# A change to a kernel

A Trainium2 kernel in raw Bass. Each change is traced through the code before it is run; then its result is given, and at the end why.

## The inputs

From the reference program:

~~~python
kernel_name = 'mk_adj_resnorm_d1_adj_r2_7bb461'
_drawn_inputs = setup_inputs
def setup_inputs(seed: int=0):
    np.random.seed(seed)
    _w = jnp.asarray
    def _rec_inputs():
        import jax
        import jax.numpy as jnp
        _gk = jax.random.key(seed)
        x = 7.22e-05 + 1 * jax.random.normal(jax.random.fold_in(_gk, 1), (16, 512, 512), jnp.float32)
        _w = (1.0 + jnp.arange(512, dtype=jnp.float32)) ** (-0.5)
        _w = _w / _w.mean()
        _pij = jnp.clip(0.0078125 * _w[:, None] * _w[None, :], 0.0, 1.0)
        _a = jax.random.uniform(jax.random.fold_in(_gk, 2), (512, 512)) < _pij
        _a = jnp.logical_or(_a, jnp.eye(512, dtype=bool))
        _af = _a.astype(jnp.float32)
        adj = _af
        return (x, adj)
    x, adj = _rec_inputs()
    def _L0_gnn_setup():
        import jax, jax.numpy as jnp
        import numpy as np
        EPS = 1e-08
        def _row_stochastic_causal(A, causal_mask):
            A = A * causal_mask
            deg = jnp.maximum(A.sum(axis=-1, keepdims=True), EPS)
            return A / deg
        key = jax.random.key(seed)
        k = jax.random.split(key, 5)
        B, N, D = (4, 1024, 512)
        s = 1.0 / np.sqrt(D)
        h = jax.random.normal(k[0], (B, N, D), dtype=jnp.float32)
        W_lang = jax.random.normal(k[1], (D, D), dtype=jnp.float32) * s
        W_grav = jax.random.normal(k[2], (D, D), dtype=jnp.float32) * s
        W_V = jax.random.normal(k[3], (D, D), dtype=jnp.float32) * s
        W_O = jax.random.normal(k[4], (D, D), dtype=jnp.float32) * s
        causal_mask = jnp.tril(jnp.ones((N, N), dtype=jnp.float32))
        gate_logit = jnp.zeros((), jnp.float32)
        log_sigma = jnp.zeros((), jnp.float32)
        return {'h': h, 'causal_mask': causal_mask, 'W_lang': W_lang, 'W_grav': W_grav, 'W_V': W_V, 'W_O': W_O, 'gate_logit': gate_logit, 'log_sigma': log_sigma}
    _L0_gnn_all = _L0_gnn_setup()
    _L0_gnn_in = {k: v for k, v in _L0_gnn_all.items() if k in ('W_lang', 'W_grav', 'W_V', 'W_O', 'gate_logit', 'log_sigma')}
    del _L0_gnn_all
    return {'x': x, 'adj': adj, 'L0_gnn_W_lang': _L0_gnn_in['W_lang'], 'L0_gnn_W_grav': _L0_gnn_in['W_grav'], 'L0_gnn_W_V': _L0_gnn_in['W_V'], 'L0_gnn_W_O': _L0_gnn_in['W_O'], 'L0_gnn_gate_logit': _L0_gnn_in['gate_logit'], 'L0_gnn_log_sigma': _L0_gnn_in['log_sigma']}
def setup_inputs(seed=0):
    import zlib
    import numpy as np
    out = dict(_drawn_inputs(seed))
    spreads = {}
    factors = {}
    for name, (base, spread) in spreads.items():
        noise = np.random.default_rng([zlib.crc32(name.encode()), seed]).standard_normal(out[name].shape)
        drawn = base * np.exp(spread * noise) if base else spread * noise
        out[name] = jnp.asarray(drawn.astype(out[name].dtype))
    for name, factor in factors.items():
        out[name] = (out[name] * factor).astype(out[name].dtype)
    return out
~~~

## The kernel

This version passes the check below. Parts that the changes do not touch are left out, as marked.

~~~python
from contextlib import ExitStack
import concourse.bass as bass
from concourse import mybir
ALU = mybir.AluOpType
ACT = mybir.ActivationFunctionType
F32 = mybir.dt.float32
F32R = mybir.dt.float32r
P = 128
EPS_DEG = 1e-8
EPS_NORM = 1e-8
EPS_LN = 1e-5
RING = 4
Q = 32
WARM_UP = 10
G_BLOCKS = [(0, 1, 2), (1, 2, 3), (2, 3), (0, 3)]
OFF_BLOCKS = [(i, j) for i in range(4) for j in G_BLOCKS[i] if j != i]
START = [(kind, k) for k in range(4) for kind in ("xT", "wgT")] + [("wlT", k) for k in range(4)]
PROLOGUE = ([("zg", k) for k in range(4)] + [("zl", k) for k in range(3)] + [("wvo", k) for k in range(4)]
            + [("zl", 3)] + [("u", k) for k in range(4)])
BATCH = ([("zg", 1, 0), ("hsq", 0, 0), ("zg", 1, 1), ("zg", 1, 2), ("zg", 1, 3), ("zl", 1, 0), ("r", 0, 0),
          ("zl", 1, 1), ("zl", 1, 2), ("zl", 1, 3), ("u", 1, 0), ("u", 1, 1), ("u", 1, 2), ("u", 1, 3)]
         + [("out", 0, i) for i in range(4)])
LAST = (BATCH[:10]
        + [("u", 1, 0), ("kT", 0, 0), ("kT", 0, 1), ("out", 0, 0), ("hsq", 1, 0), ("kT", 0, 2), ("kT", 0, 3),
           ("out", 0, 1), ("out", 0, 2), ("r", 1, 0), ("u", 1, 1), ("u", 1, 2), ("u", 1, 3), ("kT", 1, 0),
           ("out", 0, 3), ("kT", 1, 1), ("out", 1, 0), ("kT", 1, 2), ("out", 1, 1), ("kT", 1, 3), ("out", 1, 2),
           ("out", 1, 3)])
SPLIT = ("zg", "zl", "u", "kT")
def splits(tiles):
    return [t for t in tiles if t[0] in SPLIT]
class Stream:
# ... lines 32 to 35 left out
    def number(self, name):
        return self.tiles + self.place[name]
    def upto(self, name):
        return self.tiles + (self.place[name] + 1)
    def split_upto(self, name):
        return self.split + (self.place_split[name] + 1)
    def bank(self, name):
        return (self.first + self.place[name]) % RING
def graph_attention(nc, x, adj, w_lang, w_grav, w_v, w_o, gate_logit, log_sigma, out):
    B, N, D = x.shape
    T = N // P
    QN = P // Q
    assert N == D == 4 * P and B >= 4 and B % 2 == 0
    n_pro = len(PROLOGUE)
# ... lines 50 to 56 left out
    with ExitStack() as ctx:
        def sb(name, shape, dt=F32):
            return ctx.enter_context(nc.sbuf_tensor(name, shape, dt))
        def sem(name):
            return ctx.enter_context(nc.semaphore(name))
# ... lines 62 to 64 left out
        xT, zg, zl, kT = hi_lo("xT"), hi_lo("zg"), hi_lo("zl"), hi_lo("kT")
# ... lines 66 to 77 left out
        hsq = sb("hsq", [P, T])
        nsq = sb("nsq", [P, T])
# ... lines 80 to 100 left out
        g_bank = [ctx.enter_context(nc.psum_tensor(f"g_bank{i}", [P, N], F32)) for i in range(T)]
        ring = [ctx.enter_context(nc.psum_tensor(f"ring{i}", [P, N], F32)) for i in range(RING)]
# ... lines 103 to 110 left out
        neg_half_ready, scalar_exps, scalar_step = sem("neg_half_ready"), sem("scalar_exps"), sem("scalar_step")
        wv_hi, wv_split = sem("wv_hi"), sem("wv_split")
        table_loaded = sem("table_loaded")
        whole_transposed, whole_hi, whole_split = sem("whole_transposed"), sem("whole_hi"), sem("whole_split")
        stream_ready, hi_written, evacuated = sem("stream_ready"), sem("hi_written"), sem("evacuated")
        gg_rows, gg_diag, gg_off, gg_full = sem("gg_rows"), sem("gg_diag"), sem("gg_off"), sem("gg_full")
        gl_rows, gl_diag, gl_off, gl_full = sem("gl_rows"), sem("gl_diag"), sem("gl_off"), sem("gl_full")
        r_clamped, r_ready, mask_r_ready = sem("r_clamped"), sem("r_ready"), sem("mask_r_ready")
        first_mask_r_ready = sem("first_mask_r_ready")
        hsq_widened, r_widened = sem("hsq_widened"), sem("r_widened")
        exp_arg, exp_done, ag_masked, ag_scaled = sem("exp_arg"), sem("exp_done"), sem("ag_masked"), sem("ag_scaled")
        al_masked, k_ready = sem("al_masked"), sem("k_ready")
        deg_step = sem("deg_step")
        DEG_G, DEG_ALL = 3, 7
# ... lines 125 to 131 left out
        k_turned = nc.dram_tensor("k_turned", [T, P, N], F32).ap()
# ... lines 133 to 135 left out
        off_turned = nc.dram_tensor("off_turned", [2, P, len(OFF_BLOCKS) * P], F32).ap()
        off_by_part = off_turned.rearrange("g (b j) (d r) -> g d j b r", j=Q, d=QN)
        off_wide = off[:, :, :].rearrange("p s n -> p (s n)")
        block = ctx.enter_context(nc.Block())
        def all_batches(engine, batch, last_two):
            per, per_split = len(BATCH), len(splits(BATCH))
            with engine.Fori(0, (B - 2) // 2) as pair:
                for parity in range(2):
                    b = pair * 2 + parity
                    batch(b, parity, Stream(BATCH, b * per + n_pro, b * per_split + n_pro, parity * per % RING))
            b = B - 2
            last_two(b, Stream(LAST, b * per + n_pro, b * per_split + n_pro, 0))
        @block.sync
        def _(sp):
            def load_blocks(tile, blocks, loaded):
                for a in range(QN):
                    sp.dma_start(tile[a * Q:(a + 1) * Q, :, :].rearrange("j k (c i) -> j k c i", i=Q),
                                 blocks[a]).then_inc(loaded, 16)
            def store_rows(b, rows=y):
                for i in range(T):
                    sp.wait_ge(y_done, b * T + (i + 1))
                    sp.dma_start(out_rows[b][i], rows[:, i, :]).then_inc(stored, 16)
            def load_residual(b):
                sp.wait_ge(stored, b * (16 * T))
                sp.dma_start(y[:, :, :], x_rows[b]).then_inc(y_loaded, 16)
            for k in range(T):
                sp.dma_start(y[:, :, k * P:(k + 1) * P], x_rows[0][:, :, k * P:(k + 1) * P])\
                    .then_inc(x0_loaded[k], 16)
            sp.dma_start(wl_nat[:, :, :], natural(w_lang)).then_inc(wl_loaded, 16)
            sp.dma_start(wv_nat[:, :, :], natural(w_v)).then_inc(wv_loaded, 16)
            load_blocks(wo_blocks, w_o_blocks, wo_loaded)
            sp.dma_start(gate_in, gate_logit.to_broadcast([P, 1])).then_inc(scalars_loaded, 16)
            sp.dma_start(sig_in, log_sigma.to_broadcast([P, 1])).then_inc(scalars_loaded, 16)
            sp.dma_start(mask[:, :, :], natural(adj)).then_inc(adj_loaded, 16)
            sp.wait_ge(wv_split, T)
            load_blocks(xb, x_blocks[1], xb_loaded)
            def turn_off(which, b, rows_done):
                g = ("g", "l").index(which)
                sp.wait_ge(rows_done, b * T + T)
                sp.dma_start(off_turned[g], off_wide).then_inc(off_stored, 16)
                sp.wait_ge(off_stored, b * 32 + (g + 1) * 16)
                for d in range(QN):
                    sp.dma_start(off_wide[d * Q:(d + 1) * Q, :].rearrange("j (b r) -> j b r", b=QN),
                                 off_by_part[g, d]).then_inc(off_loaded, 16)
            def turn_k(b):
                for i in range(T):
                    sp.wait_ge(k_blocks, b * T + (i + 1))
                    sp.dma_start(k_turned[i], ag[:, i, :]).then_inc(k_stored[i], 16)
                    if i:
                        fetch_k(b, i - 1)
                fetch_k(b, T - 1)
            def fetch_k(b, i):
                sp.wait_ge(k_stored[i], b * 16 + 16)
                for d in range(QN):
                    sp.dma_start(al[d * Q:(d + 1) * Q, i, :].rearrange("j (b r) -> j b r", b=QN),
                                 k_by_part[i, d]).then_inc(k_loaded[i], 16)
            def load_x(b):
                sp.wait_ge(whole_transposed, b * T)
                load_blocks(xb, x_blocks[b], xb_loaded)
            def turns(b, residual=True):
                turn_off("g", b, gg_off)
                if residual:
                    load_residual(b)
                turn_off("l", b, gl_off)
                turn_k(b)
            def batch(b):
                load_x(b + 3)
                store_rows(b)
                turns(b + 1)
            def last_two(b, stream):
                sp.wait_ge(whole_transposed, b * T + 2 * T)
                sp.dma_start(y_last[:, :, :], x_rows[b + 1]).then_inc(y_last_loaded, 16)
                store_rows(b)
                store_rows(b + 1, y_last)
            load_x(2)
            turns(0, residual=False)
            with sp.Fori(0, B - 3) as step:
                batch(step)
            store_rows(B - 3)
            load_residual(B - 2)
            last_two(B - 2, None)
            sp.wait_ge(stored, 16 * T * B)
        @block.tensor
        def _(pe):
            def claim_bank(n):
                if not isinstance(n, int) or n >= RING:
                    pe.wait_ge(evacuated, n - (RING - 1))
            def transposed(bank, blocks):
                for j, blk in enumerate(blocks):
# ... lines 225 to 231 left out
            def product(psum, left, right):
                for k in range(T):
                    last = product_step(psum, left, right, k)
                return last
            def column_block(pair, i):
                return lambda k: tuple(t[:, k, i * P:(i + 1) * P] for t in pair)
            def whole_row(pair):
                return lambda k: tuple(t[:, k, :] for t in pair)
            def project(bank, kind, i):
                if kind == "zg":
                    last = product(bank[:, :], column_block(wgT, i), whole_row(xT))
                elif kind == "zl":
                    last = product(bank[:, :], column_block(wlT, i), whole_row(xT))
                else:
                    last = product(bank[:, :], column_block(xT, i), whole_row(wvo))
                last.then_inc(stream_ready, 1)
# ... lines 248 to 305 left out
            class Steps:
# ... lines 307 to 311 left out
                def gram_g(self, db, row_tiles=range(T)):
                    for i in row_tiles:
                        gram_row(zg, i, gg_rows)
                def gram_l(self, db):
                    for i in range(T):
                        pe.wait_ge(exp_arg, (self.b + db) * T + (i + 1))
                        gram_row(zl, i, gl_rows)
# ... lines 319 to 322 left out
                def hsq_as_rows(self, db):
                    pe.wait_ge(hsq_widened, (self.b + db) + 1)
                    self.column_as_rows("hsq", db, hsq_wide)
# ... lines 326 to 328 left out
                def r_as_rows(self, db):
                    pe.wait_ge(r_widened, (self.b + db) + 1)
                    self.column_as_rows("r", db, r_wide)
                def column_as_rows(self, kind, db, wide):
                    bank = self.begin((kind, db, 0))
                    nc.tensor.transpose(bank[:, 0:P], wide[:, :, :].rearrange("p s t -> p (s t)"), ident[:, :])\
                        .then_inc(stream_ready, 1)
                def project(self, kind, i):
                    bank = self.begin((kind, 1, i))
                    if (kind, i) == ("zg", 0):
                        pe.wait_ge(whole_split, self.b * T + 2 * T)
                    project(bank, kind, i)
                def transpose_k(self, db, i):
                    bank = self.begin(("kT", db, i))
                    pe.wait_ge(k_ready, (self.b + db) * T + (i + 1))
                    transposed(bank, [al[:, i, j * P:(j + 1) * P] for j in range(T)]).then_inc(stream_ready, 1)
                def aggregate(self, db, i, parity, by_dma=False):
                    bank = self.begin(("out", db, i))
                    if by_dma:
                        pe.wait_ge(kT_split, self.b * T + (i + 1))
                    else:
                        pe.wait_ge(evacuated, self.stream.upto(("kT", db, i)))
                    kT_i = [t[:, i, :].rearrange("p (k n) -> p k n", n=P) for t in kT]
                    product(bank[:, :], lambda k: tuple(t[:, k, :] for t in kT_i), whole_row(u[parity]))\
                        .then_inc(stream_ready, 1)
            def batch(b, parity, stream):
                s = Steps(b, stream)
                s.gram_g(0)
                s.project("zg", 0)
                s.hsq_as_rows(0)
                for i in range(1, T):
                    s.project("zg", i)
                s.gram_l(0)
                s.project("zl", 0)
                s.r_as_rows(0)
                for i in range(1, T):
                    s.project("zl", i)
                for i in range(T):
                    s.project("u", i)
                for i in range(T):
                    s.aggregate(0, i, parity, by_dma=True)
            def last_two(b, stream):
                s = Steps(b, stream)
                s.gram_g(0)
                s.project("zg", 0)
                s.mirror_g(0)
                for i in range(1, T):
                    s.project("zg", i)
                s.gram_l(0)
                s.project("zl", 0)
                s.mirror_l(0)
                s.r_as_rows(0)
                for i in range(1, T):
                    s.project("zl", i)
                s.project("u", 0)
                pe.wait_ge(evacuated, stream.upto(("zg", 1, T - 1)))
                pe.wait_ge(al_masked, b * T + T)
                s.gram_g(1, range(T - 1))
                s.transpose_k(0, 0)
                s.gram_g(1, [T - 1])
                s.transpose_k(0, 1)
                s.aggregate(0, 0, 0)
                s.mirror_g(1)
                s.transpose_k(0, 2)
                s.transpose_k(0, 3)
                s.aggregate(0, 1, 0)
                s.gram_l(1)
                s.aggregate(0, 2, 0)
                s.r_as_rows(1)
                s.mirror_l(1)
                s.project("u", 1)
                s.project("u", 2)
                s.project("u", 3)
                s.transpose_k(1, 0)
                s.aggregate(0, 3, 0)
                s.transpose_k(1, 1)
                pe.wait_ge(evacuated, stream.upto(("u", 1, T - 1)))
                for i in range(T):
                    s.aggregate(1, i, 1)
                    if i + 2 < T:
                        s.transpose_k(1, i + 2)
            all_batches(pe, batch, last_two)
        @block.scalar
        def _(act):
# ... lines 413 to 442 left out
            class Steps:
                def __init__(self, b, stream):
                    self.b, self.stream = b, stream
                def hi(self, kind, db, i, pair):
                    name = (kind, db, i)
                    split_hi(ring[self.stream.bank(name)], self.stream.upto(name), pair, i)
                def hi_k(self, i):
                    act.wait_ge(k_loaded[i], self.b * (16 * QN) + 16 * QN)
                    nc.scalar.activation(kT[0][:, i, :].rearrange("p (k b i) -> p k b i", k=T, i=Q),
                                         al[:, i, :].rearrange("p (b k i) -> p k b i", k=T, i=Q), ACT.Copy)\
                        .then_inc(kT_hi_written, 1)
                def copy_off(self, db, diag_read, done, row_tiles=range(T)):
                    for i in row_tiles:
                        mine = [s for s, (a, _) in enumerate(OFF_BLOCKS) if a == i]
                        j0 = OFF_BLOCKS[mine[0]][1]
                        act.wait_ge(diag_read, (self.b + db) * T + (i + 1))
                        nc.scalar.activation(off[:, mine[0]:mine[-1] + 1, :],
                                             g_bank[i][:, j0 * P:(j0 + len(mine)) * P]
                                             .rearrange("p (c n) -> p c n", n=P), ACT.Copy).then_inc(done, 1)
                def copy_mirrors(self, which, done):
                    act.wait_ge(off_loaded, self.b * (32 * QN) + (16 * QN) * (("g", "l").index(which) + 1))
                    mirrored = off_wide.rearrange("p (b s i) -> p s b i", b=QN, i=Q)
                    for j in (1, 2, 3, 0):
                        mine = [s for s, (_, c) in enumerate(OFF_BLOCKS) if c == j]
                        i0 = OFF_BLOCKS[mine[0]][0]
                        last = nc.scalar.activation(
                            g_bank[j][:, i0 * P:(i0 + len(mine)) * P].rearrange("p (s b i) -> p s b i", b=QN, i=Q),
                            mirrored[:, mine[0]:mine[-1] + 1, :, :], ACT.Copy)
                    last.then_inc(done, 1)
                def widen(self, db, ready, count, col, wide, done):
                    act.wait_ge(ready, count)
                    nc.scalar.activation(wide[:, :, :], col[:, :].unsqueeze(1).to_broadcast([P, P // T, T]),
                                         ACT.Copy).then_inc(done, 1)
                def widen_hsq(self, db):
                    self.widen(db, gg_diag, (self.b + db) * T + T, hsq, hsq_wide, hsq_widened)
                def widen_r(self, db):
                    self.widen(db, r_ready, (self.b + db) + 1, r, r_wide, r_widened)
                def exp(self, db, i):
                    act.wait_ge(exp_arg, (self.b + db) * T + (i + 1))
                    nc.scalar.activation(ag[:, i, :], ag[:, i, :], ACT.Exp, scale=inv_sigma2).then_inc(exp_done, 1)
                def scale_ag(self, db):
                    act.wait_ge(deg_step, (self.b + db) * DEG_ALL + DEG_G)
                    for i in range(T):
                        nc.scalar.activation(ag[:, i, :], ag[:, i, :], ACT.Copy, scale=scale_g[:, i:i + 1])\
                            .then_inc(ag_scaled, 1)
            def until_zl(s, by_dma=False):
                if not by_dma:
                    s.copy_off(0, gg_diag, gg_off)
                s.widen_hsq(0)
                s.hi("zg", 1, 0, zg)
                if by_dma:
                    s.copy_mirrors("g", gg_full)
                s.hi("zg", 1, 1, zg)
                s.exp(0, 0)
                s.exp(0, 1)
                s.exp(0, 2)
                s.hi("zg", 1, 2, zg)
                s.exp(0, 3)
                s.hi("zg", 1, 3, zg)
                if not by_dma:
                    s.copy_off(0, gl_diag, gl_off)
                s.widen_r(0)
                s.hi("zl", 1, 0, zl)
                if by_dma:
                    s.copy_mirrors("l", gl_full)
                s.hi("zl", 1, 1, zl)
                s.scale_ag(0)
                s.hi("zl", 1, 2, zl)
                s.hi("zl", 1, 3, zl)
            def batch(b, parity, stream):
                s = Steps(b, stream)
                until_zl(s, by_dma=True)
                for i in range(3):
                    s.hi("u", 1, i, u[1 - parity])
                s.hi_k(0)
                s.hi("u", 1, 3, u[1 - parity])
                s.hi_k(1)
                for k in range(T):
                    whole_hi_part(b + 2, k, xT)
                    if k + 2 < T:
                        s.hi_k(k + 2)
            def last_two(b, stream):
                s = Steps(b, stream)
                until_zl(s)
                s.hi("u", 1, 0, u[1])
                s.copy_off(1, gg_diag, gg_off, range(T - 1))
                s.hi("kT", 0, 0, kT)
                s.copy_off(1, gg_diag, gg_off, [T - 1])
                s.widen_hsq(1)
                s.hi("kT", 0, 1, kT)
                s.hi("kT", 0, 2, kT)
                s.hi("kT", 0, 3, kT)
                for i in range(T):
                    s.exp(1, i)
                s.copy_off(1, gl_diag, gl_off)
                s.widen_r(1)
                s.scale_ag(1)
                s.hi("u", 1, 1, u[1])
                s.hi("u", 1, 2, u[1])
                s.hi("u", 1, 3, u[1])
                s.hi("kT", 1, 0, kT)
                for i in range(1, T):
                    s.hi("kT", 1, i, kT)
            all_batches(act, batch, last_two)
        @block.vector
        def _(dve):
# ... lines 549 to 562 left out
            def x_transpose(b, k):
                if k == 0:
                    dve.wait_ge(xb_loaded, b * (16 * QN))
                whole_transpose(b, k, xb)
# ... lines 567 to 601 left out
            class Steps:
                def __init__(self, b, stream):
                    self.b, self.stream = b, stream
                def rows(self, db, i):
                    return (self.b + db) * T + (i + 1)
                def lo(self, kind, db, i, pair):
                    name = (kind, db, i)
                    split_lo(ring[self.stream.bank(name)], self.stream.split_upto(name), pair, i)
                def diagonals(self, db, rows_done, factor, col, done, row_tiles=range(T), turned=None):
                    for i in row_tiles:
                        dve.wait_ge(rows_done, self.rows(db, i))
                        nc.vector.scalar_tensor_tensor(
                            out=diag_out[:, i, :], in0=g_bank[i][:, i * P:(i + 1) * P], scalar=factor,
                            in1=ident[:, :], op0=ALU.mult, op1=ALU.mult, accum_out=col[:, i:i + 1])\
                            .then_inc(done, 1)
                        if turned is not None:
                            mine = [s for s, (a, _) in enumerate(OFF_BLOCKS) if a == i]
                            j0 = OFF_BLOCKS[mine[0]][1]
                            nc.vector.transpose(
                                off_wide.rearrange("p (d s i) -> p s d i", d=QN, i=Q)[:, mine[0]:mine[-1] + 1],
                                g_bank[i][:, j0 * P:(j0 + len(mine)) * P]).then_inc(turned, 1)
                def repeat_row(self, kind, db):
                    bank = ring[self.stream.bank((kind, db, 0))]
                    dve.wait_ge(stream_ready, self.stream.upto((kind, db, 0)))
                    nc.vector.memset(wait_carrier[:, ("hsq", "r").index(kind)], 0.0)
                    for t in range(T):
                        last = nc.vector.stream_shuffle(row[:, t * P:(t + 1) * P], bank[:, 0:P], [t] * Q)
                    last.then_inc(evacuated, 1)
                def exponent(self, db, i):
                    nc.vector.scalar_tensor_tensor(
                        out=ag[:, i, :], in0=g_bank[i][:, :], scalar=hsq[:, i:i + 1], in1=row[:, :],
                        op0=ALU.subtract, op1=ALU.subtract).then_inc(exp_arg, 1)
                def exponents_row(self, db):
                    self.repeat_row("hsq", db)
                    self.exponents_full(db)
                def exponents_full(self, db):
                    dve.wait_ge(gg_full, (self.b + db) + 1)
                    dve.wait_ge(evacuated, self.stream.upto(("hsq", db, 0)))
                def mask_ag(self, db, i):
                    dve.wait_ge(exp_done, self.rows(db, i))
                    nc.vector.scalar_tensor_tensor(
                        out=ag[:, i, :], in0=ag[:, i, :], scalar=1.0, in1=mask[:, i, :],
                        op0=ALU.min, op1=ALU.mult, accum_out=sum_g[:, i:i + 1]).then_inc(ag_masked, 1)
                def scale_of_ag(self, db):
                    dve.wait_ge(ag_masked, self.rows(db, T - 1))
                    step = (self.b + db) * DEG_ALL
                    nc.vector.tensor_scalar_max(deg[:, 0, :], sum_g[:, :], EPS_DEG).then_inc(deg_step, 1)
                    dve.wait_ge(deg_step, step + 1)
                    nc.vector.reciprocal(deg[:, 1, :], deg[:, 0, :]).then_inc(deg_step, 1)
                    dve.wait_ge(deg_step, step + 2)
                    nc.vector.tensor_scalar_mul(scale_g[:, :], deg[:, 1, :], w_g).then_inc(deg_step, 1)
                def clamp_norms(self, db):
                    dve.wait_ge(gl_diag, self.rows(db, T - 1))
                    nc.vector.tensor_scalar_max(nsq_max[:, :], nsq[:, :], EPS_NORM * EPS_NORM)\
                        .then_inc(r_clamped, 1)
                def scale_first_mask(self, db):
                    dve.wait_ge(evacuated, self.stream.upto(("r", db, 0)))
                    nc.vector.tensor_tensor(mask_r[:, 0, :], mask[:, 0, :], row[:, :], ALU.mult)\
                        .then_inc(first_mask_r_ready, 1)
                def mask_al(self, db, i):
                    if i == 0:
                        dve.wait_ge(gl_full, (self.b + db) + 1)
                    if db == 0:
                        dve.wait_ge(mask_r_ready, self.rows(0, i))
                    elif i == 0:
                        dve.wait_ge(first_mask_r_ready, 1)
                    else:
                        dve.wait_ge(mask_r_ready, (self.b + db) * T + i)
                    nc.vector.scalar_tensor_tensor(
                        out=al[:, i, :], in0=g_bank[i][:, :], scalar=0.0, in1=mask_r[:, i, :],
                        op0=ALU.max, op1=ALU.mult, accum_out=sum_l[:, i:i + 1]).then_inc(al_masked, 1)
                def scale_of_al(self, db, first=0, end=T, earlier=0):
                    dve.wait_ge(al_masked, self.rows(db, end - 1))
                    step = (self.b + db) * DEG_ALL + (earlier * (DEG_ALL - DEG_G))
                    c = slice(first, end)
                    nc.vector.tensor_tensor(deg[:, 2, c], sum_l[:, c], r[:, c], ALU.mult).then_inc(deg_step, 1)
                    dve.wait_ge(deg_step, step + 4)
                    nc.vector.tensor_scalar_max(deg[:, 3, c], deg[:, 2, c], EPS_DEG).then_inc(deg_step, 1)
                    dve.wait_ge(deg_step, step + 5)
                    nc.vector.reciprocal(deg[:, 4, c], deg[:, 3, c]).then_inc(deg_step, 1)
                    dve.wait_ge(deg_step, step + 6)
                    nc.vector.scalar_tensor_tensor(out=scale_l[:, c], in0=deg[:, 4, c], scalar=w_l, in1=r[:, c],
                                                   op0=ALU.mult, op1=ALU.mult).then_inc(deg_step, 1)
                    dve.wait_ge(deg_step, step + 7)
                def combine(self, db, i):
                    dve.wait_ge(ag_scaled, self.rows(db, i))
                    nc.vector.scalar_tensor_tensor(
                        out=al[:, i, :], in0=al[:, i, :], scalar=scale_l[:, i:i + 1], in1=ag[:, i, :],
                        op0=ALU.mult, op1=ALU.add).then_inc(k_ready, 1)
                def turn_k(self, i):
                    dve.wait_ge(k_ready, self.rows(0, i))
                    nc.vector.transpose(ag[:, i, :].rearrange("p (d k i) -> p k d i", d=QN, i=Q), al[:, i, :])\
                        .then_inc(k_blocks, 1)
                def lo_k(self, i):
                    dve.wait_ge(kT_hi_written, self.rows(0, i))
                    nc.vector.tensor_tensor(kT[1][:, i, :].rearrange("p (k b i) -> p k b i", k=T, i=Q),
                                            al[:, i, :].rearrange("p (b k i) -> p k b i", k=T, i=Q),
                                            kT[0][:, i, :].bitcast(F32).rearrange("p (k b i) -> p k b i", k=T, i=Q),
                                            ALU.subtract).then_inc(kT_split, 1)
                def y(self, db):
                    return y_last if db else y
                def residual(self, db, i):
                    name, y_b = ("out", db, i), self.y(db)
                    if i == 0:
                        if db:
                            dve.wait_ge(y_last_loaded, 16)
                        else:
                            dve.wait_ge(y_loaded, self.b * 16)
                    dve.wait_ge(stream_ready, self.stream.upto(name))
                    nc.vector.tensor_tensor(y_b[:, i, :], ring[self.stream.bank(name)][:, :], y_b[:, i, :], ALU.add)\
                        .then_inc(evacuated, 1)
                def row_sums(self, db, i):
                    y_b = self.y(db)
                    dve.wait_ge(evacuated, self.stream.upto(("out", db, i)))
                    nc.vector.bn_stats(bn[:, i, :], y_b[:, i, :]).then_inc(bn_written, 1)
                def statistics(self, db, i):
                    dve.wait_ge(mask_ready, 1)
                    dve.wait_ge(bn_written, self.rows(db, i))
                    nc.vector.bn_aggr(mv[:, i, :], bn[:, i, :]).then_inc(moments, 1)
                    dve.wait_ge(moments, self.rows(db, i))
                    nc.vector.tensor_scalar_add(var_eps[:, i:i + 1], mv[:, i, 1:2], EPS_LN).then_inc(var_ready, 1)
                def normalise(self, db, i):
                    dve.wait_ge(rstd_ready, self.rows(db, i))
                    nc.vector.tensor_scalar(self.y(db)[:, i, :], self.y(db)[:, i, :], mv[:, i, 0:1], rstd[:, i:i + 1],
                                            ALU.subtract, ALU.mult).then_inc(y_done, 1)
            def until_zl(s, by_dma=False):
                s.diagonals(0, gg_rows, 0.5, hsq, gg_diag, turned=gg_off if by_dma else None)
                s.lo("zg", 1, 0, zg)
                s.repeat_row("hsq", 0)
                s.lo("zg", 1, 1, zg)
                s.exponents_full(0)
                for i in range(T):
                    s.exponent(0, i)
                s.mask_ag(0, 0)
                s.mask_ag(0, 1)
                s.lo("zg", 1, 2, zg)
                s.mask_ag(0, 2)
                s.lo("zg", 1, 3, zg)
                s.mask_ag(0, 3)
                s.scale_of_ag(0)
                s.diagonals(0, gl_rows, 1.0, nsq, gl_diag, turned=gl_off if by_dma else None)
                s.clamp_norms(0)
                s.lo("zl", 1, 0, zl)
                s.repeat_row("r", 0)
                s.lo("zl", 1, 1, zl)
                s.mask_al(0, 0)
                s.mask_al(0, 1)
                s.lo("zl", 1, 2, zl)
                s.mask_al(0, 2)
                s.mask_al(0, 3)
                s.scale_of_al(0)
            def batch(b, parity, stream):
                s = Steps(b, stream)
                u_next = u[1 - parity]
                until_zl(s, by_dma=True)
                s.combine(0, 0)
                s.lo("zl", 1, 3, zl)
                s.turn_k(0)
                s.combine(0, 1)
                s.lo("u", 1, 0, u_next)
                s.turn_k(1)
                s.combine(0, 2)
                s.combine(0, 3)
                s.turn_k(2)
                s.turn_k(3)
                s.lo("u", 1, 1, u_next)
                s.lo("u", 1, 2, u_next)
                s.lo_k(0)
                x_transpose(b + 2, 0)
                s.lo("u", 1, 3, u_next)
                s.lo_k(1)
                for i in range(T):
                    if i + 1 < T:
                        x_transpose(b + 2, i + 1)
                    whole_lo_part(b + 2, i, xT)
                    s.residual(0, i)
                    s.row_sums(0, i)
                    if i + 2 < T:
                        s.lo_k(i + 2)
                    s.statistics(0, i)
                    if i:
                        s.normalise(0, i - 1)
                s.normalise(0, T - 1)
            def last_two(b, stream):
                s = Steps(b, stream)
                until_zl(s)
                s.lo("zl", 1, 3, zl)
                s.lo("u", 1, 0, u[1])
                for i in range(T):
                    s.combine(0, i)
                s.diagonals(1, gg_rows, 0.5, hsq, gg_diag, range(T - 1))
                s.lo("kT", 0, 0, kT)
                s.diagonals(1, gg_rows, 0.5, hsq, gg_diag, [T - 1])
                s.lo("kT", 0, 1, kT)
# ... lines 796 to 853 left out
        def _(pool):
            nc.gpsimd.memset(neg_half[:, :], -0.5).then_inc(neg_half_ready, 1)
            nc.gpsimd.memset(ident[:, :], 0.0).then_inc(ident_cleared, 1)
            pool.wait_ge(ident_cleared, 1)
            nc.gpsimd.affine_select(out=ident[:, :], in_=ident[:, :], compare_op=ALU.not_equal, fill=1.0, base=0,
                                    pattern=[[-1, P]], channel_multiplier=1).then_inc(ident_ready, 1)
            for k in range(T):
                pool.wait_ge(wv_hi, k + 1)
                nc.gpsimd.tensor_tensor(wv[1][:, k, :], wv_nat[:, k, :], wv[0][:, k, :].bitcast(F32),
                                        ALU.subtract).then_inc(wv_split, 1)
            pool.wait_ge(adj_loaded, 16)
            nc.gpsimd.affine_select(out=mask[:, :, :], in_=mask[:, :, :], compare_op=ALU.not_equal, fill=0.0,
                                    base=0, pattern=[[P, T], [-1, N]], channel_multiplier=1).then_inc(mask_ready, 1)
            pool.wait_ge(neg_half_ready, 1)
            pool.wait_ge(mask_ready, 1)
            def inverse_norms(b):
                pool.wait_ge(r_clamped, b + 1)
                nc.gpsimd.tensor_tensor(r[:, :], nsq_max[:, :], neg_half[:, :], ALU.pow).then_inc(r_ready, 1)
            def scale_mask(stream, db, first=0):
                pool.wait_ge(evacuated, stream.upto(("r", db, 0)))
                for i in range(first, T):
                    nc.gpsimd.tensor_tensor(mask_r[:, i, :], mask[:, i, :], row[:, :], ALU.mult)\
                        .then_inc(mask_r_ready, 1)
            def inverse_deviations(b, row_tiles=range(T)):
                for i in row_tiles:
                    pool.wait_ge(var_ready, b * T + (i + 1))
                    nc.gpsimd.tensor_tensor(rstd[:, i:i + 1], var_eps[:, i:i + 1], neg_half[:, 0:1], ALU.pow)\
                        .then_inc(rstd_ready, 1)
            def batch(b, parity, stream):
                inverse_norms(b)
                scale_mask(stream, 0)
                inverse_deviations(b)
            def last_two(b, stream):
                inverse_norms(b)
                scale_mask(stream, 0)
                inverse_deviations(b, range(2))
                inverse_norms(b + 1)
                scale_mask(stream, 1, first=1)
                inverse_deviations(b, [2, 3])
                inverse_deviations(b + 1)
            all_batches(pool, batch, last_two)
_INS = ["x", "adj", "L0_gnn_W_lang", "L0_gnn_W_grav", "L0_gnn_W_V", "L0_gnn_W_O", "L0_gnn_gate_logit",
        "L0_gnn_log_sigma"]
def kernel(**inputs):
# ... lines 898 to 903 left out
    for name in _INS:
# ... lines 905 to 908 left out
        args.append(nc.dram_tensor(f"in_{name}_dram", a.shape, _mybir.dt.from_np(a.dtype), kind="ExternalInput").ap())
    shape = arrays["in_x_dram"].shape
    args.append(nc.dram_tensor("out_0_dram", shape, _mybir.dt.float32, kind="ExternalOutput").ap())
# ... lines 912 to 915 left out
~~~

## The check

Each version is built for the chip and then run in the instruction-level simulator with its race detector on. The run must end, and the outputs must be finite and agree with the reference within bounds. A version can fail by a data race, a semaphore race, a deadlock, NaN or inf, wrong values, a read of memory that it has not written, or a refusal by the build. The simulator fills memory that was never written with NaN and refuses most reads of bytes that still belong to an earlier tile. The race detector takes semaphore waits and drains, with what follows from them, as order. Queue order serves between TensorE's matmuls and transposes, except in the row-tile case below; on another engine it does not order a compute instruction's write after an earlier compute instruction's read, whatever the distance. It also counts as data races, when nothing orders them, two engines on one PSUM bank and 32-partition quadrant, reads included; two matmuls from different row tiles of one tiling mode into one bank and quadrant; and two Pool instructions in which different Q7 cores both read or both write the same 16 partitions, the cores being counted from each operand's start partition. A wait on an engine's compute instruction covers its earlier compute instructions. Most reads of SBUF or PSUM bytes last written under another tensor's name are refused, padding included.

## Change 1, to the kernel above

~~~diff
--- before.py
+++ after.py
@@ -17,10 +17,10 @@
 START = [(kind, k) for k in range(4) for kind in ("xT", "wgT")] + [("wlT", k) for k in range(4)]
 PROLOGUE = ([("zg", k) for k in range(4)] + [("zl", k) for k in range(3)] + [("wvo", k) for k in range(4)]
             + [("zl", 3)] + [("u", k) for k in range(4)])
-BATCH = ([("zg", 1, 0), ("hsq", 0, 0), ("zg", 1, 1), ("zg", 1, 2), ("zg", 1, 3), ("zl", 1, 0), ("r", 0, 0),
+BATCH = ([("zg", 1, 0), ("hsq", 0, 0), ("zg", 1, 1), ("zg", 1, 2), ("zg", 1, 3), ("r", 0, 0), ("zl", 1, 0),
           ("zl", 1, 1), ("zl", 1, 2), ("zl", 1, 3), ("u", 1, 0), ("u", 1, 1), ("u", 1, 2), ("u", 1, 3)]
          + [("out", 0, i) for i in range(4)])
-LAST = (BATCH[:10]
+LAST = (BATCH[:5] + [BATCH[6], BATCH[5]] + BATCH[7:10]
         + [("u", 1, 0), ("kT", 0, 0), ("kT", 0, 1), ("out", 0, 0), ("hsq", 1, 0), ("kT", 0, 2), ("kT", 0, 3),
            ("out", 0, 1), ("out", 0, 2), ("r", 1, 0), ("u", 1, 1), ("u", 1, 2), ("u", 1, 3), ("kT", 1, 0),
            ("out", 0, 3), ("kT", 1, 1), ("out", 1, 0), ("kT", 1, 2), ("out", 1, 1), ("kT", 1, 3), ("out", 1, 2),
@@ -114,6 +114,7 @@
         whole_transposed, whole_hi, whole_split = sem("whole_transposed"), sem("whole_hi"), sem("whole_split")
         stream_ready, hi_written, evacuated = sem("stream_ready"), sem("hi_written"), sem("evacuated")
         gg_rows, gg_diag, gg_off, gg_full = sem("gg_rows"), sem("gg_diag"), sem("gg_off"), sem("gg_full")
+        gg_copied, gl_copied = sem("gg_copied"), sem("gl_copied")
         gl_rows, gl_diag, gl_off, gl_full = sem("gl_rows"), sem("gl_diag"), sem("gl_off"), sem("gl_full")
         r_clamped, r_ready, mask_r_ready = sem("r_clamped"), sem("r_ready"), sem("mask_r_ready")
         first_mask_r_ready = sem("first_mask_r_ready")
@@ -139,10 +140,8 @@
         block = ctx.enter_context(nc.Block())
         def all_batches(engine, batch, last_two):
             per, per_split = len(BATCH), len(splits(BATCH))
-            with engine.Fori(0, (B - 2) // 2) as pair:
-                for parity in range(2):
-                    b = pair * 2 + parity
-                    batch(b, parity, Stream(BATCH, b * per + n_pro, b * per_split + n_pro, parity * per % RING))
+            for b in range(B - 2):
+                batch(b, b % 2, Stream(BATCH, b * per + n_pro, b * per_split + n_pro, b * per % RING))
             b = B - 2
             last_two(b, Stream(LAST, b * per + n_pro, b * per_split + n_pro, 0))
         @block.sync
@@ -192,28 +191,21 @@
             def load_x(b):
                 sp.wait_ge(whole_transposed, b * T)
                 load_blocks(xb, x_blocks[b], xb_loaded)
-            def turns(b, residual=True):
+            def batch(b, parity, stream):
                 turn_off("g", b, gg_off)
-                if residual:
+                load_x(b + 2)
+                turn_off("l", b, gl_off)
+                if b:
                     load_residual(b)
-                turn_off("l", b, gl_off)
                 turn_k(b)
-            def batch(b):
-                load_x(b + 3)
                 store_rows(b)
-                turns(b + 1)
             def last_two(b, stream):
+                load_residual(b)
                 sp.wait_ge(whole_transposed, b * T + 2 * T)
                 sp.dma_start(y_last[:, :, :], x_rows[b + 1]).then_inc(y_last_loaded, 16)
                 store_rows(b)
                 store_rows(b + 1, y_last)
-            load_x(2)
-            turns(0, residual=False)
-            with sp.Fori(0, B - 3) as step:
-                batch(step)
-            store_rows(B - 3)
-            load_residual(B - 2)
-            last_two(B - 2, None)
+            all_batches(sp, batch, last_two)
             sp.wait_ge(stored, 16 * T * B)
         @block.tensor
         def _(pe):
@@ -356,12 +348,12 @@
                 s.gram_g(0)
                 s.project("zg", 0)
                 s.hsq_as_rows(0)
-                for i in range(1, T):
-                    s.project("zg", i)
+                s.project("zg", 1)
+                s.project("zg", 2)
                 s.gram_l(0)
-                s.project("zl", 0)
+                s.project("zg", 3)
                 s.r_as_rows(0)
-                for i in range(1, T):
+                for i in range(T):
                     s.project("zl", i)
                 for i in range(T):
                     s.project("u", i)
@@ -459,16 +451,15 @@
                         nc.scalar.activation(off[:, mine[0]:mine[-1] + 1, :],
                                              g_bank[i][:, j0 * P:(j0 + len(mine)) * P]
                                              .rearrange("p (c n) -> p c n", n=P), ACT.Copy).then_inc(done, 1)
-                def copy_mirrors(self, which, done):
+                def copy_mirrors(self, which, done, banks):
                     act.wait_ge(off_loaded, self.b * (32 * QN) + (16 * QN) * (("g", "l").index(which) + 1))
                     mirrored = off_wide.rearrange("p (b s i) -> p s b i", b=QN, i=Q)
-                    for j in (1, 2, 3, 0):
+                    for j in banks:
                         mine = [s for s, (_, c) in enumerate(OFF_BLOCKS) if c == j]
                         i0 = OFF_BLOCKS[mine[0]][0]
-                        last = nc.scalar.activation(
+                        nc.scalar.activation(
                             g_bank[j][:, i0 * P:(i0 + len(mine)) * P].rearrange("p (s b i) -> p s b i", b=QN, i=Q),
-                            mirrored[:, mine[0]:mine[-1] + 1, :, :], ACT.Copy)
-                    last.then_inc(done, 1)
+                            mirrored[:, mine[0]:mine[-1] + 1, :, :], ACT.Copy).then_inc(done, 1)
                 def widen(self, db, ready, count, col, wide, done):
                     act.wait_ge(ready, count)
                     nc.scalar.activation(wide[:, :, :], col[:, :].unsqueeze(1).to_broadcast([P, P // T, T]),
@@ -480,38 +471,30 @@
                 def exp(self, db, i):
                     act.wait_ge(exp_arg, (self.b + db) * T + (i + 1))
                     nc.scalar.activation(ag[:, i, :], ag[:, i, :], ACT.Exp, scale=inv_sigma2).then_inc(exp_done, 1)
-                def scale_ag(self, db):
+                def scale_ag(self, db, row_tiles=range(T)):
                     act.wait_ge(deg_step, (self.b + db) * DEG_ALL + DEG_G)
-                    for i in range(T):
+                    for i in row_tiles:
                         nc.scalar.activation(ag[:, i, :], ag[:, i, :], ACT.Copy, scale=scale_g[:, i:i + 1])\
                             .then_inc(ag_scaled, 1)
-            def until_zl(s, by_dma=False):
-                if not by_dma:
-                    s.copy_off(0, gg_diag, gg_off)
+            def batch(b, parity, stream):
+                s = Steps(b, stream)
                 s.widen_hsq(0)
                 s.hi("zg", 1, 0, zg)
-                if by_dma:
-                    s.copy_mirrors("g", gg_full)
                 s.hi("zg", 1, 1, zg)
+                s.copy_mirrors("g", gg_copied, range(T))
                 s.exp(0, 0)
+                s.hi("zg", 1, 2, zg)
                 s.exp(0, 1)
                 s.exp(0, 2)
-                s.hi("zg", 1, 2, zg)
                 s.exp(0, 3)
+                s.widen_r(0)
+                s.scale_ag(0, range(2))
                 s.hi("zg", 1, 3, zg)
-                if not by_dma:
-                    s.copy_off(0, gl_diag, gl_off)
-                s.widen_r(0)
+                s.scale_ag(0, range(2, T))
                 s.hi("zl", 1, 0, zl)
-                if by_dma:
-                    s.copy_mirrors("l", gl_full)
-                s.hi("zl", 1, 1, zl)
-                s.scale_ag(0)
-                s.hi("zl", 1, 2, zl)
-                s.hi("zl", 1, 3, zl)
-            def batch(b, parity, stream):
-                s = Steps(b, stream)
-                until_zl(s, by_dma=True)
+                s.copy_mirrors("l", gl_copied, range(T))
+                for i in range(1, T):
+                    s.hi("zl", 1, i, zl)
                 for i in range(3):
                     s.hi("u", 1, i, u[1 - parity])
                 s.hi_k(0)
@@ -523,7 +506,23 @@
                         s.hi_k(k + 2)
             def last_two(b, stream):
                 s = Steps(b, stream)
-                until_zl(s)
+                s.copy_off(0, gg_diag, gg_off)
+                s.widen_hsq(0)
+                s.hi("zg", 1, 0, zg)
+                s.exp(0, 0)
+                s.hi("zg", 1, 1, zg)
+                s.exp(0, 1)
+                s.exp(0, 2)
+                s.hi("zg", 1, 2, zg)
+                s.exp(0, 3)
+                s.hi("zg", 1, 3, zg)
+                s.copy_off(0, gl_diag, gl_off)
+                s.widen_r(0)
+                s.hi("zl", 1, 0, zl)
+                s.hi("zl", 1, 1, zl)
+                s.scale_ag(0)
+                s.hi("zl", 1, 2, zl)
+                s.hi("zl", 1, 3, zl)
                 s.hi("u", 1, 0, u[1])
                 s.copy_off(1, gg_diag, gg_off, range(T - 1))
                 s.hi("kT", 0, 0, kT)
@@ -627,7 +626,11 @@
                     for t in range(T):
                         last = nc.vector.stream_shuffle(row[:, t * P:(t + 1) * P], bank[:, 0:P], [t] * Q)
                     last.then_inc(evacuated, 1)
-                def exponent(self, db, i):
+                def exponent(self, db, i, copied=False):
+                    if copied:
+                        dve.wait_ge(gg_copied, self.rows(db, i))
+                        if i == 0:
+                            dve.wait_ge(evacuated, self.stream.upto(("hsq", db, 0)))
                     nc.vector.scalar_tensor_tensor(
                         out=ag[:, i, :], in0=g_bank[i][:, :], scalar=hsq[:, i:i + 1], in1=row[:, :],
                         op0=ALU.subtract, op1=ALU.subtract).then_inc(exp_arg, 1)
@@ -635,7 +638,7 @@
                     self.repeat_row("hsq", db)
                     self.exponents_full(db)
                 def exponents_full(self, db):
-                    dve.wait_ge(gg_full, (self.b + db) + 1)
+                    dve.wait_ge(gg_full, db + 1)
                     dve.wait_ge(evacuated, self.stream.upto(("hsq", db, 0)))
                 def mask_ag(self, db, i):
                     dve.wait_ge(exp_done, self.rows(db, i))
@@ -658,9 +661,13 @@
                     dve.wait_ge(evacuated, self.stream.upto(("r", db, 0)))
                     nc.vector.tensor_tensor(mask_r[:, 0, :], mask[:, 0, :], row[:, :], ALU.mult)\
                         .then_inc(first_mask_r_ready, 1)
-                def mask_al(self, db, i):
-                    if i == 0:
-                        dve.wait_ge(gl_full, (self.b + db) + 1)
+                def mask_al(self, db, i, copied=False):
+                    if copied:
+                        dve.wait_ge(gl_copied, self.rows(db, T - 1))
+                    elif db == 0 and self.b < B - 2:
+                        pass
+                    elif i == 0:
+                        dve.wait_ge(gl_full, db + 1)
                     if db == 0:
                         dve.wait_ge(mask_r_ready, self.rows(0, i))
                     elif i == 0:
@@ -724,52 +731,52 @@
                     dve.wait_ge(rstd_ready, self.rows(db, i))
                     nc.vector.tensor_scalar(self.y(db)[:, i, :], self.y(db)[:, i, :], mv[:, i, 0:1], rstd[:, i:i + 1],
                                             ALU.subtract, ALU.mult).then_inc(y_done, 1)
-            def until_zl(s, by_dma=False):
-                s.diagonals(0, gg_rows, 0.5, hsq, gg_diag, turned=gg_off if by_dma else None)
+            def batch(b, parity, stream):
+                s = Steps(b, stream)
+                u_next = u[1 - parity]
+                s.diagonals(0, gg_rows, 0.5, hsq, gg_diag, turned=gg_off)
                 s.lo("zg", 1, 0, zg)
                 s.repeat_row("hsq", 0)
                 s.lo("zg", 1, 1, zg)
-                s.exponents_full(0)
-                for i in range(T):
-                    s.exponent(0, i)
+                for i in range(T):
+                    s.exponent(0, i, copied=True)
                 s.mask_ag(0, 0)
+                s.lo("zg", 1, 2, zg)
+                s.diagonals(0, gl_rows, 1.0, nsq, gl_diag, [0], turned=gl_off)
                 s.mask_ag(0, 1)
-                s.lo("zg", 1, 2, zg)
                 s.mask_ag(0, 2)
+                s.diagonals(0, gl_rows, 1.0, nsq, gl_diag, [1], turned=gl_off)
+                s.mask_ag(0, 3)
+                s.diagonals(0, gl_rows, 1.0, nsq, gl_diag, [2], turned=gl_off)
+                s.scale_of_ag(0)
+                s.diagonals(0, gl_rows, 1.0, nsq, gl_diag, [3], turned=gl_off)
+                s.clamp_norms(0)
+                s.repeat_row("r", 0)
                 s.lo("zg", 1, 3, zg)
-                s.mask_ag(0, 3)
-                s.scale_of_ag(0)
-                s.diagonals(0, gl_rows, 1.0, nsq, gl_diag, turned=gl_off if by_dma else None)
-                s.clamp_norms(0)
                 s.lo("zl", 1, 0, zl)
-                s.repeat_row("r", 0)
+                s.mask_al(0, 0, copied=True)
+                s.mask_al(0, 1)
                 s.lo("zl", 1, 1, zl)
-                s.mask_al(0, 0)
-                s.mask_al(0, 1)
-                s.lo("zl", 1, 2, zl)
                 s.mask_al(0, 2)
                 s.mask_al(0, 3)
                 s.scale_of_al(0)
-            def batch(b, parity, stream):
-                s = Steps(b, stream)
-                u_next = u[1 - parity]
-                until_zl(s, by_dma=True)
                 s.combine(0, 0)
-                s.lo("zl", 1, 3, zl)
+                s.lo("zl", 1, 2, zl)
                 s.turn_k(0)
                 s.combine(0, 1)
-                s.lo("u", 1, 0, u_next)
+                s.combine(0, 2)
                 s.turn_k(1)
-                s.combine(0, 2)
                 s.combine(0, 3)
                 s.turn_k(2)
+                s.lo("zl", 1, 3, zl)
                 s.turn_k(3)
+                s.lo("u", 1, 0, u_next)
                 s.lo("u", 1, 1, u_next)
+                s.lo_k(0)
                 s.lo("u", 1, 2, u_next)
-                s.lo_k(0)
+                s.lo_k(1)
                 x_transpose(b + 2, 0)
                 s.lo("u", 1, 3, u_next)
-                s.lo_k(1)
                 for i in range(T):
                     if i + 1 < T:
                         x_transpose(b + 2, i + 1)
@@ -784,8 +791,31 @@
                 s.normalise(0, T - 1)
             def last_two(b, stream):
                 s = Steps(b, stream)
-                until_zl(s)
+                s.diagonals(0, gg_rows, 0.5, hsq, gg_diag)
+                s.lo("zg", 1, 0, zg)
+                s.exponents_row(0)
+                for i in range(T):
+                    s.exponent(0, i)
+                s.lo("zg", 1, 1, zg)
+                s.mask_ag(0, 0)
+                s.mask_ag(0, 1)
+                s.lo("zg", 1, 2, zg)
+                s.mask_ag(0, 2)
+                s.lo("zg", 1, 3, zg)
+                s.mask_ag(0, 3)
+                s.scale_of_ag(0)
+                s.diagonals(0, gl_rows, 1.0, nsq, gl_diag)
+                s.clamp_norms(0)
+                s.lo("zl", 1, 0, zl)
+                s.repeat_row("r", 0)
+                s.lo("zl", 1, 1, zl)
+                s.lo("zl", 1, 2, zl)
+                s.mask_al(0, 0)
+                s.mask_al(0, 1)
                 s.lo("zl", 1, 3, zl)
+                s.mask_al(0, 2)
+                s.mask_al(0, 3)
+                s.scale_of_al(0)
                 s.lo("u", 1, 0, u[1])
                 for i in range(T):
                     s.combine(0, i)
~~~

### Trace

1. Hunks in order.
 - `BATCH`: `("r", 0, 0)` moves ahead of `("zl", 1, 0)`. `LAST` swaps the two back.
 - New semaphores `gg_copied` and `gl_copied`.
 - `all_batches`: the hardware loop becomes a Python loop, with `b` an int and first bank `b * per % RING`.
 - Sync: `batch` is now turn g, `load_x(b + 2)`, turn l, residual, `turn_k`, store.
 - TensorE: `gram_l` moves between zg 2 and zg 3, and the r transpose goes before zl 0.
 - ScalarE: `copy_mirrors` increments per bank; `scale_ag` is split; `until_zl` is inlined in two forms.
 - VectorE: `exponent` and `mask_al` take `copied`; `gg_full` and `gl_full` wait for `db + 1`; the batch order is rewritten, with `lo`, `repeat_row` and `diagonals` moved.

2. `LAST`. New `BATCH[:5]` is zg0, hsq, zg1, zg2, zg3; then `BATCH[6]` = zl0, `BATCH[5]` = r, then zl1 to zl3. That is the old `LAST` prefix, and TensorE in `last_two` issues in that order. It is unchanged.

3. Loop and counts. `per` is 18 and `n_pro` is 16. Batch 0 has first bank 0, batch 1 has 18 % 4 = 2, batch 2 has 36 % 4 = 0, equal to the old `parity * per % RING`. In batch 0, `tiles` = 16.

4. Sync order. Does `load_x(b + 2)` arrive in time? In batch 0 it waits `whole_transposed` ≥ 8, and `x_transpose(2, 0)` waits for 2 loads into `xb`: x_blocks[1] from the prologue and this one. Residual loads run for b = 1 up to B-2, so `y_loaded` reaches `self.b * 16`. `load_residual(b)` waits `stored` ≥ b*64, which the previous `store_rows` supplies. No cycle shows here. `whole_transpose` is not printed.

5. `off` reuse. Does the turn of the l rows overwrite `off` while ScalarE still copies the g mirrors from it? The first `diagonals(0, gl_rows, ..., [0], turned=gl_off)` follows `exponent(0, 3, copied=True)`, which waits `gg_copied` ≥ b*4 + 4. Each mirror copy increments once, over `range(T)`, so all four have finished. The line `dve.wait_ge(gg_copied, self.rows(db, i))` closes it.

6. `g_bank` sharing. `exponent` i reads bank i after `gg_copied` ≥ b*4 + i + 1, and bank i is the i-th copied. `gram_l` row i overwrites bank i only after `exp_arg` i + 1. For l, `mask_al(0, 0, copied=True)` waits for all four copies, and the later rows follow the same wait on VectorE. These accesses are ordered.

7. `gg_full` and `gl_full`. The batches no longer increment them, so `db + 1` counts only the mirrors of `last_two`. `mirror_g` and `mirror_l` are not printed; the old increment per batch was one, which agrees with the new count.

8. Ring evacuation. `claim_bank(n)` waits `evacuated >= n - (RING - 1)`. This is one counter shared by all ring tiles, so reaching n - 3 means that tile n - 4 is drained only if VectorE evacuates in stream order. Places in the new `BATCH`, batch 0:
 - zg0 0 (bank 0), hsq 1 (bank 1), zg1 2 (bank 2), zg2 3 (bank 3),
 - zg3 4 (bank 0), r 5 (bank 1), zl0 6 (bank 2), zl1 7 (bank 3), zl2 8 (bank 0).

 VectorE order in the new batch: lo zg0, `repeat_row("hsq", 0)`, lo zg1, lo zg2, then

 `s.repeat_row("r", 0)`
 `s.lo("zg", 1, 3, zg)`
 `s.lo("zl", 1, 0, zl)`

 Is r drained before zg3, against the stream order zg3, r? It is. `repeat_row` ends with `last.then_inc(evacuated, 1)`, so the values after batch start are 17 (zg0), 18 (hsq), 19 (zg1), 20 (zg2), 21 (r), 22 (zg3). The old order was zg3, zl0, r in both lists, so the count and tiles agreed.

9. Which claim is met too early? zl2 has number 16 + 8 = 24 and claims with `evacuated` ≥ 21. It writes bank (0 + 8) % 4 = 0, zg3's bank. The value 21 is reached by `repeat_row("r", 0)`, before `lo("zg", 1, 3)` has begun. `split_lo` is not printed, but `lo` passes it `ring[self.stream.bank(name)]`, bank 0, and the passing count leaves one `evacuated` increment for each split tile. `begin` is not printed either; the claim formula is.

10. Does another wait order zl2 after zg3's readers? TensorE in order: zg3, `r_as_rows` (waits `r_widened` ≥ 1), zl0 (`evacuated` ≥ 19), zl1 (≥ 20), zl2 (≥ 21). `project` adds a wait only for `("zg", 0)`. The `r_widened` increment comes from `s.widen_r(0)` on ScalarE, issued before `s.scale_ag(0, range(2))` and `s.hi("zg", 1, 3, zg)`, so it covers neither. `repeat_row` waits `stream_ready` up to r, meaning only that TensorE wrote zg3 and r. Thus neither the ScalarE hi read nor the VectorE lo read of bank 0 is ordered before zl2's write.

11. Can the accesses overlap in time? After the r transpose, TensorE needs only zl0, zl1 and the count of 21 from `repeat_row` before zl2, while ScalarE has two 512-wide scales before hi zg3 and VectorE begins lo zg3 only after that `repeat_row`. Even without overlap, waits give no order. Under the Trainium skill's PSUM page, a TensorE write against a ScalarE or VectorE read on one bank and quadrant is a collision, and finite wrong data may follow. By the check's terms it is a data race.

12. The neighbouring count: `scale_mask` on Pool waits `evacuated` ≥ `upto(("r", 0, 0))` = 22, reached by lo zg3 after r on the same queue; a wait covers earlier instructions, so `row` is safe there. From 22 on, the counts agree again: zl0 is 23, zl1 is 24.

13. Is there a hang earlier in batch 0? `gram_l` waits on exponents, which need `gg_copied`, hence off loads, hence `gg_off` from the diagonals; zg2 is claimed from prologue drains. `clamp_norms` to Pool `pow` to `widen_r` to the r transpose to `repeat_row` is a straight chain. lo zg3 needs hi zg3, which needs `deg_step` 3 from the earlier `scale_of_ag`. `lo_k(1)` needs `hi_k(1)`, which follows hi u3, whose TensorE claim of tile 13 needs ten drains, all earlier. No cycle shows.

14. Weighing. The swapped drain of r and zg3 against a counting semaphore frees bank 0 one tile early in batch 0 and in every looped batch. No wait on the page restores the order, and no earlier fault was found. The forecast is a data race on the ring bank, zl2's matmul against the split reads of zg3.

Verdict before the run: it fails with a data race (chance of passing: 4 in 100).

### Result

The version failed with a data race.

~~~text
PsumBankConflict: PSUM bank conflict (core 0): PE WRITE(ring0) and the earlier Activation READ(ring0) both use PSUM bank 4, partitions 0-31, and nothing orders them: the earlier instruction is Activation instruction #63 and engine PE is only synchronized with Activation instructions through #60.
Prior Instruction I-6319 : ACT Activation wait:S[stream_ready]>=21 out=[dt.float32r@zg_hi_set+1536:[[2048, 128], [1, 512]]] in=[dt.float32@ring0_set:[[512, 128], [1, 512]], 0, 1, 0] func=ActivationFunctionType.Copy  update:S[hi_written]++1
Current Instruction I-1363 :  PE Matmult wait:S[evacuated]>=21 out=[dt.float32@ring0_set:[[512, 128], [1, 512]]] in=[dt.float32r@xT_hi_set:[[2048, 128], [1, 512]], dt.float32r@wlT_hi_set+256:[[2048, 128], [1, 128]]] start_tensor_calc=True stop_tensor_calc=False tile_size=(128, 128) tile_position=(0, 0) 
~~~

## Trying a fix

Step 9 found this, with step 10 on the missing order. The message's Matmult with `evacuated` ≥ 21 writing `ring0` is zl2's; Activation #63, reading `ring0` into `zg_hi`, is `s.hi("zg", 1, 3, zg)`; the reach through #60 fits `s.widen_r(0)`, two scales before #61 to #63's end.

~~~diff
--- before.py
+++ after.py
@@ -752,6 +752,6 @@
                 s.diagonals(0, gl_rows, 1.0, nsq, gl_diag, [3], turned=gl_off)
                 s.clamp_norms(0)
+                s.lo("zg", 1, 3, zg)
                 s.repeat_row("r", 0)
-                s.lo("zg", 1, 3, zg)
                 s.lo("zl", 1, 0, zl)
                 s.mask_al(0, 0, copied=True)
~~~

The drains now follow the new `BATCH`: zg3 gives 21 and r gives 22, so zl2's claim follows zg3's low read and, through it, the high read. Pool's wait for 22 still means r. The new risk is a cycle: `lo` of zg3 needs ScalarE past `widen_r` and two scales, all fed by `clamp_norms` and `scale_of_ag`, which come earlier. The other looped drains match the stream. A later hidden fault remains the main doubt. Chance of passing: 88 in 100.

The patched version passed the check.

The run confirms the swap of two lines under the simulator; the patched version was not run on a chip. It cures the fault. It gives up repeating the r row while ScalarE still scales and splits zg3: `s.repeat_row("r", 0)` now follows zg3's drain. Pool's `scale_mask` waited for zg3's drain before the patch as well, since its count of 22 needed both drains. That this drain covers the high read was a guess at the unprinted `split_lo`. No other printed drain order needs mending.

## Why change 1 failed

`claim_bank(n)` waits `evacuated >= n - (RING - 1)` on one counter shared by all ring tiles. Where nothing else orders the bank's reuse, a claim is therefore safe only if the drains that reach its count include the tile that last used the claimed bank. Draining in `BATCH` order gives that for every claim; a swap breaks it for a claim whose count falls between the swapped drains. That rule comes from the code. Before the change zg3, zl0 and r stood in one order in both lists, and that protected each claim.

On a chip. Nothing holds zl2 back either. By the PSUM page an overlap is a `PSUM_COLLISION` with wrong read data, and an earlier write would replace zg3 before its split.

The trace in hindsight. The forecast was right. Steps 8 and 9 decided it: the swapped drains and zl2's claim at 21. Step 10 ruled out `r_widened` as an ordering wait.

One detail of step 14 is false: in the odd batches the first bank is 2, so zg3 and zl2 share bank 2 of the ring there, not bank 0; the early claim is the same.

Step 7 rested on the unprinted `mirror_g` and `mirror_l`, step 4 on `whole_transpose`, and steps 9 and 10 on `split_lo` and `begin`. The patched version keeps step 7's counts and step 4's load order and passed, which supports both for the simulator only.

To carry over. When a change reorders tiles in a ring whose slots are freed by one counting semaphore, list the drain order on the evacuating engine beside the issue order, and test each claim value where the two differ.
